# A change to a kernel

A Trainium2 kernel in raw Bass for eight cores. Each change is traced through the code before it is run; then its result is given, and at the end why.

## The inputs

The reference program's inputs, by name, type and shape, before any split over the cores:

~~~text
L0_attn_x: float32 [8, 2048, 2048]
L0_attn_Wi: float32 [128, 2048]
L0_attn_Wo: float32 [2048, 128]
L0_attn_A_log: float32 [128, 16]
L0_attn_Wb: float32 [16, 128]
L0_attn_Wc: float32 [16, 128]
L0_attn_Wdt: float32 [128, 128]
L0_attn_b_dt: float32 [128]
L0_attn_Wg: float32 [128, 2048]
L0_ffn_w_norm: float32 [2048]
L0_ffn_w_gv: float32 [16384, 2048]
L0_ffn_w_out: float32 [2048, 8192]
~~~

## The kernel

This version passes the check below. Parts that the changes do not touch are left out, as marked.

~~~python
import contextlib
import itertools
import numpy as np
import concourse.bass as bass
import concourse.mybir as mybir
from concourse.bass_utils import run_bass_kernel_spmd
F32 = mybir.dt.float32
BF16 = mybir.dt.bfloat16
FP8 = mybir.dt.float8e4
FP16 = mybir.dt.float16
ALU = mybir.AluOpType
AF = mybir.ActivationFunctionType
AX = mybir.AxisListType
S = 2048
D = 2048
NSC = 128
KST = 16
H = 8192
TS = 512
NTS = S // TS
DC = D // 128
HC = H // 128
NT = S // 128
# ... lines 24 to 30 stand in the diff
NU = 2
NQS = 10
NW = 3
NSET = 2 * HC
GATE, VAL = 1, 0
PB, PD, PC, PA = range(4)
CH = (("P1", PA, "A11", "B11", True), ("P7", PD, "S3", "T3", True),
      ("P2", PB, "A12", "B21", True), ("P6", PA, "S2", "T2", False),
      ("P4", PD, "A22", "T4", False), ("P3", PC, "S4", "B22", True),
      ("P5", PA, "S1", "T1", False))
OX = (("P1", PA, "A11", "B11"), ("P7", PD, "S3", "T3"), ("P2", PB, "A12", "B21"),
      ("P4", PD, "A22", "T4"), ("P6", PA, "S2", "T2"), ("P3", PC, "S4", "B22"),
      ("P5", PA, "S1", "T1"))
FOLD = ((PA, 0, 0), (PD, 3, 1), (PB, 0, 2), (PD, 2, 3), (PA, 2, 4), (PC, 1, 5), (PA, 1, 6),
        (PA, 3, 6))
FOLD_PREV = {2: 0, 4: 3, 6: 5, 7: 1}
FOLD_END = (2, 4, 6, 7)
UOP = ("A11", "A21", "S3", "A12", "A22", "S1", "S2", "S4")
URUN = {"A11": 0, "S3": 1, "A12": 2, "A22": 3, "S2": 4, "S4": 5, "S1": 6}
WROW = {"B11": 0, "B22": 1, "B21": 2, "B12": 3, "T1": 4, "T2": 5, "T4": 6, "T3": 7}
NRUN = 32
NPAIR = 16
NUS = 11
AOP = {"A11": 0, "A12": 1, "A22": 2, "S1": 3, "S2": 4, "S3": 5, "S4": 6}
SUM, SSQ, MU, MU2, VAR, SD, RS, V1, V2, SD2, RI, GM, HM, RH, SR, SUMB = range(16)
def n_sign(jp, h, i):
    p = (0, 2, 1, 3)[i] if jp == 0 else i
    return 4 * (2 * jp + (h == VAL)) + p + 1
def n_wsum(jp, h, name):
    return 4 * (2 * jp + (h == VAL)) + {"S3": 1, "S1": 2, "S2": 3, "S4": 4}[name]
def n_prod(n, name):
    order = ("P1", "P2", "P7", "P6", "P4", "P3", "P5") if n == 0 else tuple(c[0] for c in CH)
    return 7 * n + order.index(name) + 1
def n_snap(n, name):
    return 4 * n + ("p1", "p7", "u2", "u4").index(name) + 1
def n_gate(n, v):
    return 2 * (n // 2) + v + 1
def front_loads():
    seq = [("wi",), ("wg",)] + [("xq", 0, c) for c in range(4)] + [("wo",)]
    g = [0]
    def act(n=1):
        for _ in range(n):
            if g[0] < 2 * HC - 2:
                seq.append(("act", g[0]))
                g[0] += 1
    def dve(keep=False):
        if g[0] < 2 * HC - (0 if keep else 2):
            seq.append(("keep" if keep else "dve", g[0]))
            g[0] += 1
    act(2)
    for t in range(NSTEP + 22):
        q, k = divmod(t, KST)
        if t < NSTEP and q + 1 < NTS and k in (1, 3, 5, 7):
            seq.append(("xq", q + 1, (k - 1) // 2))
        act(2 if t < NSTEP and t % 4 == 3 else 1)
        if t >= NSTEP + 8:
            dve()
    for _ in range(NTS):
        dve()
        act()
    while g[0] < 2 * HC - 2:
        act()
        dve()
    dve(True)
    dve(True)
    return seq
ABS_SETS = 44
def out_jobs(n):
    if n == ABS_SETS - 2:
        return 2 * HC - 6 * (ABS_SETS // 2 - 1)
    if n % 2:
        return 1 if n < ABS_SETS - 2 or n in (61, 77, 93, 109, 117) else 0
    if n >= NSET - 2:
        return 0
    return 5 if n < ABS_SETS else 3
WPASS = [int(c) for c in "00101010101010010101010101010111"]
def wpair(M):
    p = WPASS[M]
    return p, WPASS[:M].count(p)
def has_base(i):
# ... lines 111 to 134 left out
    return plan
UNIT_RUNS = [0, 0, 0, 3, 3, 3, 2, 3, 3, 2, 3, 3, 2, 3, 2]
def unit_range(r):
    a = sum(UNIT_RUNS[:r])
    return range(a, a + (UNIT_RUNS[r] if r < len(UNIT_RUNS) else 0))
def opair(G):
    return G if G < 8 else (G - 9) % 8
def n_om(r, x):
    return 7 * r + x + 1
def n_cb(r, k):
    return 8 * r + k + 1
def ulist(m):
    G, l = divmod(m, 8)
    return 2 * opair(G) + (l // 2) % 2, 4 * (G // 8) + 2 * (l // 4) + l % 2
def ustage(m):
    return m if m < 5 else (m - 5) % 3
def uturn(m):
    return 1 if m < 5 else (m - 5) // 3 + 1 + (ustage(m) < 3)
def n_ra(m):
    return m // 2 + 1
def n_rd(m):
    return (m + 1) // 2
def wslot(dp, x):
    return (0, 1, 2, 4, 5, 6, 3)[x] if dp == 0 else 7 + x
def half_loads():
    seq, o = [], 0
    for n in range(NSET):
        jp, s = divmod(n, 4)
        if n == 0:
            seq += [("gv", 0, VAL, i) for i in (0, 2, 1, 3)]
        if s in (1, 3) and jp + 1 < HC // 2:
            seq += [("gv", jp + 1, GATE if s == 1 else VAL, i) for i in range(4)]
        for i in range(out_jobs(n)):
            seq.append(("out", o))
            o += 1
    return seq
G_TILES = [(j, h) for j in range(2, HC) for h in (1, 0)] + [(0, 0), (1, 0), (0, 1), (1, 1)]
def build_program():
    nc = bass.Bass("TRN2", target_bir_lowering=False)
    st = contextlib.ExitStack()
    def din(name, shape):
        return nc.dram_tensor(name, shape, F32, kind="ExternalInput").ap()
    xq = din("xq", [NTS, 4, 128, 4 * TS])
    xn = din("xn", [NT, 128, D])
    wiT = din("wiT", [128, DC * NSC])
    wgT = din("wgT", [128, DC * NSC])
    wdtT = din("wdtT", [NSC, NSC])
    wbT = din("wbT", [NSC, KST])
    wcT = din("wcT", [NSC, KST])
    woT = din("woT", [NSC, D])
    alog = din("alog", [NSC, KST])
    bdt = din("bdt", [NSC, 1])
    wnrep = din("wnrep", [1, D])
    wgvt = din("wgvt", [HC, 2, 128, DC * 128])
    woutT = din("woutT", [HC, 128, D])
    out = nc.dram_tensor("out", [NT, 128, D], F32, kind="ExternalOutput").ap()
    u_sp = nc.dram_tensor("u_sp", [NT, HC // 2, 128, 256], F32, kind="Internal").ap()
    y_sp = nc.dram_tensor("y_sp", [NSC, S], F32, kind="Internal").ap()
    wo_sp = nc.dram_tensor("wo_sp", [NSC, D], BF16, kind="Internal").ap()
    qo_sp = nc.dram_tensor("qo_sp", [2, 8, 2, 128, 16, 256], BF16, kind="Internal").ap()
    r_sp = nc.dram_tensor("r_sp", [8, 2, 128, 4 * TS], F32, kind="Internal").ap()
    def sb(stack, name, shape, dt, side="left"):
        return stack.enter_context(nc.sbuf_tensor(name, shape, dt, side=side))
    def ps(stack, name, shape, dt=F32):
        return stack.enter_context(nc.psum_tensor(name, shape, dt))
    onesf = sb(st, "onesf", [128, 128], F32)
    identf = sb(st, "identf", [128, 128], F32)
    identb = sb(st, "identb", [128, 128], BF16)
    magn = sb(st, "magn", [128, 1], F32)
    magp = sb(st, "magp", [128, 1], F32)
    epsc = sb(st, "epsc", [128, 1], F32)
    nega = sb(st, "nega", [NSC, KST], F32)
    bdt_s = sb(st, "bdt_s", [NSC, 1], F32)
    accg = sb(st, "accg", [128, 2 * HC], F32)
    acco = sb(st, "acco", [128, 2 * HC], F32)
    red2 = sb(st, "red2", [128, 2], F32)
    wsc = sb(st, "wsc", [128, 8], F32)
    st1 = sb(st, "st1", [128, 16 * NT], F32)
    hcl = sb(st, "hcl", [128, NT], F32)
    c1c = sb(st, "c1c", [128, NT], F32)
# ... lines 215 to 223 stand in the diff
    wi_s = sb(sB, "wi_s", [128, DC * NSC], BF16, "right")
    wg_s = sb(sB, "wg_s", [128, DC * NSC], BF16, "right")
    wdt_s = sb(sB, "wdt_s", [NSC, NSC], BF16, "right")
    wdt_f = sb(sB, "wdt_f", [NSC, NSC], F32, "right")
    wbc_f = sb(sB, "wbc_f", [NSC, 2 * KST], F32, "right")
    wbc_b = sb(sB, "wbc_b", [NSC, 2 * KST], BF16, "right")
    alog_s = sb(sB, "alog_s", [NSC, KST], F32, "right")
    carry = sb(sB, "carry", [NSC, KST], F32, "right")
    zbf = sb(sB, "zbf", [NSC, 2 * TS], BF16, "right")
    gsil = sb(sB, "gsil", [NSC, 2 * TS], F32, "right")
    dt_s = sb(sB, "dt_s", [NSC, 2 * TS], F32, "right")
    w_s = sb(sB, "w_s", [NSC, 2 * TS], F32, "right")
    sp2 = sb(sB, "sp2", [NSC, TS], F32, "right")
    ak = sb(sB, "ak", [NSC, 3 * TS], F32, "right")
    uk = sb(sB, "uk", [NSC, 2 * TS], F32, "right")
    stk = sb(sB, "stk", [NSC, 2 * TS], F32, "right")
    pk = sb(sB, "pk", [NSC, 2 * TS], F32, "right")
    yf = sb(sB, "yf", [NSC, TS], F32, "right")
# ... lines 242 to 248 stand in the diff
    c1b = sb(sQ, "c1b", [128, S], F32, "right")
    sA.close()
    Tb = sb(sQ, "Tb", [128, 3 * 8 * TS], FP16, "right")
    sA = contextlib.ExitStack()
    dg = sb(sA, "dg", [128, 2 * TS], F32)
    sA.close()
    sR.close()
    sF = contextlib.ExitStack()
    wop = sb(sF, "wop", [128, NW * 7 * 1024], FP8)
    wa21 = sb(sF, "wa21", [128, 1024], FP8)
    sn = sb(sF, "sn", [128, 4 * TS], F32)
    sg = sb(sF, "sg", [128, 4 * TS], F32)
    Mx = sb(sF, "Mx", [128, S], F32)
    ub = sb(sF, "ub", [128, NU * 2 * TS], F32)
    qs = sb(sF, "qs", [128, NQS * 1024], FP8)
    sF.close()
    s2 = contextlib.ExitStack()
    lt1 = sb(s2, "lt1", [128, 4 * TS], F32)
    wqF = sb(s2, "wqF", [128, 6 * 16 * TS], FP8)
    lt0 = sb(s2, "lt0", [128, 4 * TS], F32)
    s2.close()
    sQ.close()
    pA = contextlib.ExitStack()
    pz = ps(pA, "pz", [NSC, TS])
    pg = ps(pA, "pg", [NSC, TS])
    pb = ps(pA, "pb", [NSC, TS])
    pc = ps(pA, "pc", [NSC, TS])
    py = ps(pA, "py", [NSC, TS])
    pwo = ps(pA, "pwo", [128, 2 * TS])
    ptr = ps(pA, "ptr", [128, D // 2], BF16)
    pA.close()
    pF = contextlib.ExitStack()
    pvg = ps(pF, "pvg", [128, 8 * TS])
    pF.close()
    def sem(name):
        return st.enter_context(nc.semaphore(name))
    s_small, s_wn, s_ysp, s_y0 = sem("small"), sem("wn"), sem("ysp"), sem("y0")
    s_const, s_vconst, s_wdt, s_nega0, s_nega = (sem(n) for n in (
        "const", "vconst", "wdt", "nega0", "nega"))
    rfull = [sem(f"rfull{i}") for i in range(RING)]
    rfree = [sem(f"rfree{i}") for i in range(RING)]
    xfull = [sem(f"xfull{i}") for i in range(NX)]
    s_zg, s_zb, s_gs, s_dtm, s_ln, s_dt, s_w = (sem(n) for n in (
        "zg", "zb", "gs", "dtm", "ln", "dt", "w"))
    s_ak, s_uk, s_st, s_p, s_pb, s_pc, s_yacc, s_cy = (sem(n) for n in (
        "ak", "uk", "st", "p", "pb", "pc", "yacc", "cy"))
    s_yf, s_ybf, s_pwo, s_add, s_sq, s_var, s_v2, s_rt, s_rnd, s_qb, s_ptr, s_q1 = (
        sem(n) for n in ("yf", "ybf", "pwo", "add", "sq", "var", "v2", "rt", "rnd", "qb", "ptr",
                         "q1"))
    s_T, s_dg, s_cm, s_c1, s_red, s_tot, s_mean = (sem(n) for n in (
        "T", "dg", "cm", "c1", "red", "tot", "mean"))
    s_act, s_dve, s_pool = sem("act"), sem("dve"), sem("pool")
    hfull = [sem(f"hfull{i}") for i in range(NHALF)]
    s_ts, s_tsd, s_sign, s_wsum, s_oabs, s_qo, s_so = (sem(n) for n in (
        "ts", "tsd", "sign", "wsum", "oabs", "qo", "so"))
    ufree = [sem(f"us{i}") for i in range(NU)]
    ofree = [sem(f"os{i}") for i in range(NQS)]
    s_tw, s_wnp, s_wnc = sem("tw"), sem("wnp"), sem("wnc")
    s_pr, s_sn, s_x, s_yc, s_g, s_silu, s_u, s_ua, s_mx0, s_mx = (sem(n) for n in (
        "pr", "sn", "x", "yc", "g", "silu", "u", "ua", "mx0", "mx"))
    s_ored, s_otot, s_ord = sem("ored"), sem("otot"), sem("ord")
    wfull = [sem(f"wf{i}") for i in range(14)]
    ust = [sem(f"ust{i}") for i in range(5)]
    ltin = [sem(f"lnt{i}") for i in range(2)]
    rin = [sem(f"rin{i}") for i in range(3)]
    rout = [sem(f"rout{i}") for i in range(2)]
    outd = [sem(f"out{i}") for i in range(3)]
    uin = [sem(f"uin{i}") for i in range(2)]
    uout = [sem(f"uout{i}") for i in range(2)]
    s_y0b, s_wo2, s_om, s_cb, s_yl, s_mu, s_q2d, s_us, s_tu, s_sq2, s_xl, s_last = (sem(n) for n in (
        "y0b", "wo2", "om", "cb", "yl", "mu", "q2d", "us", "tu", "sq2", "xl", "last"))
# ... lines 320 to 326 stand in the diff
    R0 = -(len(FL) - 2) % RING
    def rslot(m):
        return (R0 + m) % RING
    def rturn(m):
        return (m - (rslot(m) - R0) % RING) // RING + 1
    HL = half_loads()
    HM_ = {what: m for m, what in enumerate(HL)}
    def hslot(m):
        return (4 + m) % NHALF
    def hturn(m):
        return (m - (hslot(m) - 4) % NHALF) // NHALF + 1
    def hap(m):
        return ring[:, hslot(m) * 1024:(hslot(m) + 1) * 1024]
    def col(kind, i, n=1):
        return st1[:, kind * NT + i:kind * NT + i + n]
    def half(buf, q):
        return buf[:, (q % 2) * TS:(q % 2 + 1) * TS]
    def akb(t):
        return ak[:, (t % 3) * TS:(t % 3 + 1) * TS]
    def rs(i):
        return res[:, (i % NX) * D:(i % NX + 1) * D]
    def qbi(i):
        return qb[:, (i % 2) * D:(i % 2 + 1) * D]
    xbf = q1[:].bitcast(BF16)
    def xb(q, c):
        return xbf[:, (q * DC + 4 * c) * TS:(q * DC + 4 * c + 4) * TS]
    T_OF = (Ta, Tb)
    def bop(p, name):
        B = lambda kh, q: q1[:, ((2 * p + q) * DC + 8 * kh) * TS:
                             ((2 * p + q) * DC + 8 * kh + 8) * TS]
        if name[0] == "T" and name != "T4":
            i = int(name[1]) - 1
            return T_OF[p][:, i * 8 * TS:(i + 1) * 8 * TS]
        return {"B11": B(0, 0), "B12": B(0, 1), "T4": B(0, 1), "B21": B(1, 0),
                "B22": B(1, 1)}[name]
    def n_T(p, name):
        return 4 * p + {"T3": 1, "T1": 2, "T2": 3, "T4": 4}[name]
    def aop(jp, h, name):
        c = ((2 * jp + (h == VAL)) % NW * 7 + AOP[name]) * 1024
        return wop[:, c:c + 1024]
    def wsrc(jp, h, i):
        return wgvt[2 * jp + i // 2, h][:, (i % 2) * 1024:(i % 2 + 1) * 1024]
    def osrc(i):
        return woutT[i // 2][:, (i % 2) * 1024:(i % 2 + 1) * 1024]
    def tsrc(i):
        (p, c), k = wpair(i // 4), i % 4
        h = k in (1, 3)
        return woutT[32 * p + c + (16 if k in (1, 2) else 0)][:, h * 1024:(h + 1) * 1024]
    def qsl(i):
        return qs[:, (i % NQS) * 1024:(i % NQS + 1) * 1024]
    def n_wfree(jp, h):
        if h == GATE:
            return n_prod(4 * (jp - 2) + 3, "P5") if jp >= 2 else 0
        return n_prod(4 * (jp - 1) + 2, "P5") if jp >= 1 else 0
    def bank(h, b):
        c = ((0 if h == GATE else 4) + b) * TS
        return pvg[:, c:c + TS]
    def bank2(h, b):
        c = ((0 if h == GATE else 4) + b) * TS
        return pvg[:, c:c + 2 * TS]
    def snap_of(i):
        return sn[:, i * TS:(i + 1) * TS]
    def two(buf, v):
        return buf[:, 2 * v * TS:(2 * v + 2) * TS]
    def ubm(m):
        return ub[:, (m % NU) * 2 * TS:(m % NU + 1) * 2 * TS]
    def four(ap):
        return ap.rearrange("p (j t w) -> p j t w", j=2, t=4)
    def quarter(n, v):
        return 2 * ((n // 2) % 2) + v
    s2b = c1b
    yr, wo2 = ring[:, 3072:4096].bitcast(BF16), ring[:, 4096:5120].bitcast(BF16)
    lt2 = ring[:, 3072:5120]
    ta32 = Ta[:, 0:4 * D].bitcast(F32)
    dg2 = ta32[:, D:2 * D]
    wst = Ta[:, 6144:8192].bitcast(FP8)
    q18 = q1[:].bitcast(FP8)
    uslots = [Ta[:, 8192:10240], Ta[:, 10240:12288], Tb[:, 8192:10240], Tb[:, 10240:12288],
              Tb[:, 4096:6144], Tb[:, 6144:8192], Tb[:, 0:2048], Tb[:, 2048:4096],
              Ta[:, 0:2048], Ta[:, 4096:6144], Ta[:, 2048:4096]]
    def uop(G, name):
        return uslots[(8 * G + UOP.index(name)) % NUS]
    def wop2(i):
        o, i = (q18, i) if i < 8 else (wqF, i - 8)
        return o[:, i * 8192:(i + 1) * 8192]
    def stc(m):
        k = ustage(m)
        return ring[:, k * 1024:(k + 1) * 1024] if k < 3 else q1[
            :, 12288 + (k - 3) * 2048:12288 + (k - 2) * 2048].bitcast(F32)
    def lts(r):
        return ((lt0[:], lt1[:])[r % 2] if r < 16 else (lt0[:], lt1[:], lt2)[(r - 16) % 3])
    def ltb(r, b):
        return lts(r)[:, b * TS:(b + 1) * TS]
    def obank(r, b):
        return bank(GATE if r % 2 == 0 else VAL, b)
    def rbank(k, b):
        return bank(GATE, ((PB, PD), (PB, PC))[k][b])
    def unit_bank(t):
        return wst[:, (t % 2) * 2048:(t % 2 + 1) * 2048]
    def n_us(G, name):
        return 4 * G + {"S3": 1, "S1": 2, "S2": 3, "S4": 4}[name]
    def round_wait(e, m):
        e.wait_ge(s_q2, n_ra(m))
        if m >= 1:
            e.wait_ge(s_q2d, n_rd(m))
    def slot_wait(e, G, k):
        idx = 8 * G + k
        if idx >= NUS:
            g, name = (idx - NUS) // 8, UOP[(idx - NUS) % 8]
            if name == "A21":
                e.wait_ge(s_us, 4 * g + 2)
            else:
                e.wait_ge(s_om, n_om(2 * g + 1, URUN[name]))
        elif idx < 2:
            e.wait_ge(s_pr, n_prod(NSET - 3, "P5"))
        elif idx < 8:
            e.wait_ge(s_pr, n_prod(NSET - 1, ("P7", "P6", "P5")[idx // 2 - 1]))
        elif idx == 9:
            e.wait_ge(s_rows, 4)
        else:
            e.wait_ge(s_yr, 1 if idx == 8 else 2)
    def wn_bank(c):
        return (pwo[:, 0:TS], pwo[:, TS:2 * TS], pb[:], pc[:])[c]
    def tile_step(t):
        now = divmod(t - 16, 8) if 16 <= t < 16 + NT * 4 else (None, None)
        old = divmod(t - 24, 8) if t >= 24 and (t - 24) % 8 < 6 and (t - 24) // 8 < NT // 2 else (
            None, None)
        return now, old
    LASTS = NSTEP + 22
    def sp_program(e):
        src = {"wi": lambda w: wiT, "wg": lambda w: wgT, "wo": lambda w: woT,
               "xq": lambda w: xq[w[1], w[2]]}
        for m, what in enumerate(FL):
            if rturn(m) > 1:
                e.wait_ge(rfree[rslot(m)], rturn(m) - 1)
# ... lines 462 to 470 stand in the diff
            half_free(e, HL[m])
        for i in range(NU):
            e.wait_ge(ufree[i], 16 * sum(m % NU == i for m in range(HC)))
        for m in range(3):
            load_u(e, m)
        e.dma_start(out=wo2, in_=wo_sp).then_inc(s_wo2, 16)
        for i in range(118, 128):
            e.wait_ge(ofree[i % NQS], 16 * n_all(i))
        load_x(e, 0)
        e.wait_ge(s_pr, n_prod(NSET - 3, "P5"))
        load_w(e, 0, 0, 0)
        e.dma_start(out=ta32[:, 0:1024], in_=y_sp[:, 0:1024]).then_inc(s_y0, 16)
        load_w(e, 0, 0, 1)
        for m in (3, 4):
            load_u(e, m)
        load_w(e, 0, 0, 2)
        e.dma_start(out=ta32[:, 1024:2048], in_=y_sp[:, 1024:2048]).then_inc(s_y0b, 16)
        e.wait_ge(s_pr, n_prod(NSET - 1, "P1"))
        load_w(e, 0, 0, 3)
        e.wait_ge(s_pr, n_prod(NSET - 1, "P2"))
        load_w(e, 0, 0, 4)
        for m in range(5, 8):
            load_u(e, m)
        e.wait_ge(s_pr, n_prod(NSET - 1, "P4"))
        load_w(e, 0, 0, 5)
        round_wait(e, 4)
        load_w(e, 0, 0, 6)
        e.wait_ge(s_pr, n_prod(NSET - 1, "P3"))
        load_w(e, 0, 1, 0)
        e.wait_ge(s_pr, n_prod(NSET - 1, "P5"))
        load_x(e, 1)
        load_w(e, 0, 1, 1)
        e.wait_ge(s_x, NSET)
        e.wait_ge(s_yc, NSET)
        load_w(e, 0, 1, 2)
        load_u(e, 8)
        e.wait_ge(s_mx, NSET)
        load_w(e, 0, 1, 3)
        load_u(e, 9)
        e.wait_ge(s_tr2, 2)
        load_w(e, 0, 1, 4)
        e.wait_ge(s_ua, NSET)
        for i in range(NU):
            e.wait_ge(ufree[i], 16 * sum(m % NU == i for m in range(NSET)))
        load_w(e, 0, 1, 5)
        load_w(e, 0, 1, 6)
        load_u(e, 10)
        for m in (11, 12):
            load_u(e, m)
        load_x(e, 2)
        for m in range(13, 19):
            load_u(e, m)
        load_u(e, 19)
        load_x(e, 3)
        for m in range(20, 23):
            load_u(e, m)
        for r in range(3, 14):
            load_u(e, 4 * r + 11)
            load_u(e, 4 * r + 12)
            load_x(e, r + 1)
            load_u(e, 4 * r + 13)
            load_u(e, 4 * r + 14)
        load_u(e, 67)
        w_again(e, 14, 0)
        load_u(e, 68)
        w_again(e, 14, 1)
        load_x(e, 15)
        w_again(e, 14, 2)
        load_u(e, 69)
        w_again(e, 14, 3)
        load_u(e, 70)
        w_again(e, 14, 4)
        w_again(e, 14, 5)
        load_u(e, 71)
        w_again(e, 14, 6)
        load_u(e, 72)
        w_again(e, 15, 0)
        load_u(e, 73)
        w_again(e, 15, 1)
        load_u(e, 74)
# ... lines 551 to 620 left out
    def pe_program(e):
        def zg_mm(q, c):
            m = FM[("xq", q, c)]
            e.wait_ge(rfree[rslot(m)], rturn(m))
            if c == 0:
                if q == 0:
                    e.wait_ge(rfree[rslot(1)], rturn(1))
# ... lines 628 to 646 left out
        def wo_mm(i, h):
# ... lines 648 to 650 left out
            if i == 0 and h == 0:
                m = FM[("wo",)]
                e.wait_ge(rfree[rslot(m)], rturn(m))
# ... lines 654 to 660 left out
        def trans(i, h):
# ... lines 662 to 665 left out
            for k in range(8):
                r = e.transpose(ptr[:, k * 128:(k + 1) * 128],
                                qbi(i)[:, (8 * h + k) * 128:(8 * h + k + 1) * 128], identb[:])
            r.then_inc(s_ptr, 1)
# ... lines 670 to 683 left out
        for t in range(LASTS):
# ... lines 685 to 701 left out
            (g, s), (go, so) = tile_step(t)
# ... lines 703 to 712 left out
            if go is not None:
                a, b = 2 * go, 2 * go + 1
                if 1 <= so < 5:
                    trans(*((a, 0), (a, 1), (b, 0), (b, 1))[so - 1])
# ... lines 717 to 858 left out
    def dve_program(e):
# ... lines 860 to 868 left out
        def cast(what, o):
            m = FM[what]
            e.wait_ge(rfull[rslot(m)], 16 * rturn(m))
            e.tensor_copy(out=o, in_=rap[rslot(m)]).then_inc(rfree[rslot(m)], 1)
        def abs_tile(kind):
# ... lines 874 to 878 left out
            e.wait_ge(rfull[rslot(m)], 16 * rturn(m))
            r = e.tensor_reduce(out=accg[:, i:i + 1], in_=rap[rslot(m)], axis=AX.X, op=ALU.add,
                                apply_absolute_value=True)
            if kind == "dve":
                r.then_inc(rfree[rslot(m)], 1)
            else:
                keep_n.append(mark(r))
        g_order = [(m, w[1]) for m, w in enumerate(FL) if w[0] in ("dve", "keep")]
# ... lines 887 to 943 left out
        def add_res(i, h):
            r = rs(i)[:, h * 1024:(h + 1) * 1024]
# ... lines 946 to 950 left out
        def mean(i0):
# ... lines 952 to 954 left out
            done(e.tensor_scalar_mul(out=c(MU), in0=c(SUM), scalar1=1.0 / D))
            done(e.tensor_mul(out=c(MU2), in0=c(MU), in1=c(MU)))
        def stats(i0):
            c = lambda k: col(k, i0, 2)
            e.wait_ge(s_sq, i0 + 2)
            e.scalar_tensor_tensor(out=c(VAR), in0=c(SSQ), scalar=1.0 / D, in1=c(MU2),
# ... lines 961 to 968 left out
        def g_of(i):
            if i == 0:
                e.wait_ge(s_wnc, 4)
            e.wait_ge(s_sq, i + 1)
            done(e.scalar_tensor_tensor(out=rs(i), in0=rs(i), scalar=col(MU, i), in1=wnb[:],
                                        op0=ALU.subtract, op1=ALU.mult))
            g_marks[i] = mark(e.tensor_reduce(out=col(GM, i), in_=rs(i), axis=AX.X, op=ALU.max,
# ... lines 976 to 987 left out
        def round_up(i):
            e.tensor_scalar(out=rs(i), in0=rs(i), scalar1=col(SR, i), scalar2=MAGIC, op0=ALU.mult,
# ... lines 990 to 1007 left out
        for t in range(LASTS):
# ... lines 1009 to 1013 left out
            (g, s), (go, so) = tile_step(t)
# ... lines 1015 to 1035 left out
            if go is not None and so == 0:
                round_up(2 * go + 1)
# ... lines 1038 to 1066 left out
        last_act = max(m for m, w in enumerate(FL) if w[0] == "act")
        e.wait_ge(rfree[rslot(last_act)], rturn(last_act))
# ... lines 1069 to 1071 left out
        done(e.tensor_scalar(out=wsc[:, 0:1], in0=pwo[:, 0:1], scalar1=1.0 / (2 * H * D),
# ... lines 1073 to 1136 left out
        def mean_out():
            e.wait_ge(s_otot, 1)
            e.tensor_scalar(out=wsc[:, 3:4], in0=bank(GATE, PC)[:, 0:1], scalar1=1.0 / (H * D),
# ... lines 1140 to 1259 left out
        def ln_stats(G):
# ... lines 1261 to 1266 left out
            done(e.tensor_scalar_mul(out=c(MU), in0=c(SUM), scalar1=1.0 / D))
# ... lines 1268 to 1272 left out
            e.scalar_tensor_tensor(out=c(VAR), in0=c(SSQ), scalar=1.0 / D, in1=c(MU2),
# ... lines 1274 to 1284 left out
        for i in (0, 2):
            a = ring[:, i * 1024:(i + 1) * 1024]
# ... lines 1287 to 1414 left out
            fold(r, 0)
            if ahead:
                mul(m + 2)
            if r >= 18 and r % 2 == 0:
                ln_stats(G - 1)
            fold(r, 1)
            for t in itertools.islice(todo, 1):
                unit(t)
            if r >= 18 and r % 2 == 0:
                ln_out(G - 1)
            fold(r, 2)
            if ahead:
                mul(m + 3)
                round_here(m + 3)
            fold(r, 3)
            for t in itertools.islice(todo, 1):
                unit(t)
            if ahead and r % 2:
                usum(G + 1, "S1")
                usum(G + 1, "S2")
            elif ahead:
                usum(G + 1, "S3")
            fold(r, 4)
            if ahead and r % 2:
                usum(G + 1, "S4")
            fold(r, 5)
            for t in todo:
                unit(t)
            fold(r, 6)
            if r >= 16:
                fold(r, 7)
        ln_stats(NPAIR - 1)
        ln_out(NPAIR - 1)
    def act_program(e):
        n_chain = [0]
        def done(r):
            n_chain[0] += 1
            r.then_inc(s_act, 1)
            e.wait_ge(s_act, n_chain[0])
        g_order = [(m, w[1]) for m, w in enumerate(FL) if w[0] == "act"]
        g_next = [0]
        def abs_tile(n=1):
            for _ in range(n):
                if g_next[0] >= len(g_order):
                    return
                m, i = g_order[g_next[0]]
                g_next[0] += 1
                e.wait_ge(rfull[rslot(m)], 16 * rturn(m))
                e.activation(out=rap[rslot(m)], in_=rap[rslot(m)], func=AF.Abs,
                             accum_out=accg[:, i:i + 1]).then_inc(rfree[rslot(m)], 1)
        def xload(i):
            if i < NT:
                e.dma_start(out=rs(i), in_=xn[i]).then_inc(xfull[i % NX], 16)
        def zg_out(q):
            e.wait_ge(s_zg, q + 1)
            if q >= 2:
                e.wait_ge(s_pc, 16 * (q - 1))
            e.copy(out=half(zbf, q), in_=pz[:]).then_inc(s_zb, 1)
            if q >= 2:
                e.wait_ge(s_yf, q - 1)
            e.activation(out=half(gsil, q), in_=pg[:], func=AF.Silu).then_inc(s_gs, 1)
        def softplus(q):
            d = half(dt_s, q)
            e.wait_ge(s_dtm, q + 1)
            if q == 0:
                e.wait_ge(s_small, 80)
            if q >= 2:
                e.wait_ge(s_ak, 16 * (q - 1))
            e.activation(out=d, in_=pg[:], func=AF.Relu, bias=bdt_s[:])
            if q >= 1:
                e.wait_ge(s_dt, q)
            done(e.activation(out=sp2[:], in_=pg[:], func=AF.Abs, bias=bdt_s[:]))
            r = e.activation(out=sp2[:], in_=sp2[:], func=AF.Exp, scale=-1.0)
            if q == 0:
                n_chain[0] += 1
                r.then_inc(s_act, 1)
                e.activation(out=nega[:], in_=alog_s[:], func=AF.Exp).then_inc(s_nega0, 1)
                e.wait_ge(s_act, n_chain[0])
            else:
                done(r)
# ... lines 1495 to 1503 stand in the diff
            e.wait_ge(s_v2 if k else s_var, i0 // 2 + 1)
            if i0 == 0 and k == 0:
                e.wait_ge(s_vconst, 4)
            e.activation(out=c(SD2 if k else SD), in_=c(V2 if k else VAR), func=AF.Sqrt,
                         bias=epsc[:]).then_inc(s_rt, 1)
        def round_down(i):
            e.wait_ge(s_rnd, i + 1)
            if i >= 2:
                e.wait_ge(s_ptr, 2 * (i - 2) + 2)
            e.activation(out=qbi(i), in_=rs(i), func=AF.Identity, bias=magn[:]).then_inc(s_qb, 1)
        def trans_out(i, h):
            ts, c0 = i // 4, (i % 4) * 128
            o = q1[:, (ts * DC + 8 * h) * TS:(ts * DC + 8 * h + 8) * TS].rearrange(
                "p (k w) -> p k w", k=8)[:, :, c0:c0 + 128]
            e.wait_ge(s_ptr, 2 * i + h + 1)
            e.copy(out=o, in_=ptr.ap().rearrange("p (k w) -> p k w", k=8)).then_inc(s_q1, 1)
        for i in range(NX):
            xload(i)
        e.wait_ge(s_wnp, 4)
        for c in range(4):
            e.copy(out=wnb[:, c * TS:(c + 1) * TS], in_=wn_bank(c)).then_inc(s_wnc, 1)
        zg_out(0)
        softplus(0)
        abs_tile(2)
        for t in range(LASTS):
            q, k = divmod(t, KST)
            if t < NSTEP and q + 1 < NTS:
                if k == 10:
# ... lines 1532 to 1548 stand in the diff
                    round_down(a + so)
                    e.wait_ge(s_qb, a + so + 1)
                    xload(a + so + NX)
                else:
                    trans_out(*((a, 0), (a, 1), (b, 0), (b, 1))[so - 2])
        for b in range(NTS):
            abs_tile(1)
            if b == 0:
                e.wait_ge(s_yacc, NSTEP)
                e.wait_ge(s_ysp, 16 * (NTS + 1))
            e.wait_ge(s_cm, b + 1)
            e.copy(out=c1b[:, b * TS:(b + 1) * TS], in_=(pb, pc)[b % 2][:]).then_inc(s_c1, 1)
        while g_next[0] < len(g_order):
            abs_tile(1)
        e.wait_ge(s_mean, 1)
        def sign(jp, h, i, a):
            o = aop(jp, h, ("A11", "A12", None, "A22")[i]) if i != 2 else wa21[:]
            if i == 2 and (jp, h) != (0, GATE):
                e.wait_ge(s_wsum, n_wsum(jp, h, "S1") - 4)
            if i == 0 and n_wfree(jp, h):
                e.wait_ge(s_pr, n_wfree(jp, h))
            e.activation(out=o, in_=a, func=AF.Sign, bias=magn[:], saturate=False).then_inc(
                s_sign, 1)
        n_scaled = [2]
        def tern(jp, h, i):
            n_scaled[0] += 1
            e.wait_ge(s_ts, n_scaled[0])
            sign(jp, h, i, hap(HM_[("gv", jp, h, i)]))
        def abs_out(i):
            m = HM_[("out", i)]
            e.wait_ge(hfull[hslot(m)], 16 * hturn(m))
            e.activation(out=hap(m), in_=hap(m), func=AF.Abs,
                         accum_out=acco[:, i:i + 1]).then_inc(s_oabs, 1)
        def store_base(i):
            (p, c), k = wpair(i // 4), i % 4
            e.wait_ge(s_qo, i + 1)
            e.dma_start(out=qo_sp[p, k, :, :, c, :].rearrange("d p w -> p d w"),
                        in_=qsl(i).bitcast(BF16).rearrange("p (d w) -> p d w", d=2)).then_inc(
                            ofree[i % NQS], 16)
        def store_sums(M):
            z = wpair(M)[1]
            for n, k in enumerate((0, 3, 1, 2)):
                i = 4 * M + k
                e.wait_ge(s_tw, 4 * z + n + 1)
                e.dma_start(out=qo_sp[0, 4 + k, :, :, z, :].rearrange("d p w -> p d w"),
                            in_=qsl(i).bitcast(BF16).rearrange("p (d w) -> p d w", d=2)).then_inc(
                                ofree[i % NQS], 16)
        def tern_out(i):
            m = HM_[("out", 2 * HC + i)]
            e.wait_ge(hfull[hslot(m)], 16 * hturn(m))
            if i == 0:
                e.wait_ge(s_so, 1)
            r = e.activation(out=hap(m), in_=hap(m), func=AF.Identity, scale=wsc[:, 4:5],
                             bias=magp[:])
            n_chain[0] += 1
            r.then_inc(s_act, 1)
            if i >= 1 and has_base(i - 1):
                store_base(i - 1)
            if i >= 9 and (i - 9) % 4 == 0 and WPASS[(i - 9) // 4] == 0:
                store_sums((i - 9) // 4)
            e.wait_ge(s_act, n_chain[0])
            if i >= NQS:
                e.wait_ge(ofree[i % NQS], 16 * n_before(i))
            e.activation(out=qsl(i), in_=hap(m), func=AF.Sign, bias=magn[:],
                         saturate=False).then_inc(s_qo, 1)
        SN = {"p1": (0, "P1", PA), "u2": (1, "P6", PA), "u4": (2, "P5", PA), "p7": (3, "P7", PD)}
        def snap(n, name):
            i, prod, b = SN[name]
            e.wait_ge(s_pr, n_prod(n, prod))
            if n >= 1:
                e.wait_ge(s_x if i < 2 else s_yc, n)
            e.copy(out=snap_of(i), in_=bank(1 - n % 2, b)).then_inc(s_sn, 1)
        def through(n, v):
            h, m, q = 1 - n % 2, 2 * (n // 2) + v, quarter(n, v)
            if h == GATE:
                e.wait_ge(s_g, n_gate(n, v))
                e.activation(out=two(sg, v), in_=two(sg, v), func=AF.Silu).then_inc(s_silu, 1)
            else:
                e.wait_ge(s_u, m + 1)
                e.dma_start(out=u_sp[4 * q:4 * q + 4, n // 4].rearrange("t p w -> p t w"),
# ... lines 1629 to 1647 left out
        for x, i in enumerate((0, 2, 1, 3)):
# ... lines 1649 to 1652 left out
            sign(0, GATE, i, ring[:, i * 1024:(i + 1) * 1024])
# ... lines 1654 to 1697 left out
        def squares(r, k):
# ... lines 1699 to 1707 left out
            e.activation(out=wst[:, 0:1024].bitcast(BF16), in_=ltb(r, blk), func=AF.Square,
# ... lines 1709 to 1751 left out
    def pool_program(e):
# ... lines 1753 to 1763 left out
        e.wait_ge(rfree[rslot(m)], rturn(m))
# ... lines 1765 to 1777 left out
        for t in range(LASTS):
            q, k = divmod(t, KST)
            if t < NSTEP and q + 1 < NTS and k in (1, 3, 5, 7):
                c = (k - 1) // 2
                m = FM[("xq", q + 1, c)]
                e.wait_ge(rfull[rslot(m)], 16 * rturn(m))
                e.tensor_copy(out=xb(q + 1, c), in_=rap[rslot(m)]).then_inc(rfree[rslot(m)], 1)
# ... lines 1785 to 1797 left out
        for i in (1, 3):
            scale(ring[:, i * 1024:(i + 1) * 1024])
# ... lines 1800 to 1845 left out
    st.close()
    return nc
def kernel(L0_attn_x, L0_attn_Wi, L0_attn_Wo, L0_attn_A_log, L0_attn_Wb,
# ... lines 1849 to 1856 left out
    shared = {
# ... lines 1858 to 1860 left out
        "wnrep": f(a(L0_ffn_w_norm).reshape(1, D)),
        "wgvt": f(W4.transpose(1, 0, 4, 3, 2).reshape(HC, 2, 128, DC * 128)),
        "woutT": f(a(L0_ffn_w_out).T.reshape(HC, 128, D)),
# ... lines 1864 to 1866 left out
    for b in range(B):
# ... lines 1868 to 1870 left out
        m["xn"] = f(x[b]).reshape(NT, 128, D)
        in_maps.append(m)
    res = run_bass_kernel_spmd(nc, in_maps, core_ids=list(range(B)))
    out = np.empty((B, S, D), np.float32)
    for b in range(B):
        out[b] = np.asarray(res.results[b]["out"]).reshape(S, D)
    return out
~~~

## The check

Each version is built for the chip and then run in the instruction-level simulator with its race detector on. The run must end, and the outputs must be finite and agree with the reference within bounds. A version can fail by a data race, a semaphore race, a deadlock, NaN or inf, wrong values, a read of memory that it has not written, or a refusal by the build. The simulator fills memory that was never written with NaN and refuses most reads of bytes that still belong to an earlier tile.

## Change 1, to the kernel above

~~~diff
--- before.py
+++ after.py
@@ -24,7 +24,7 @@
 EPS = 1e-5
 QB = 127.0
 MAGIC = 12582912.0
-RING = 4
+RING = 5
 NX = 4
 NSTEP = NTS * KST
 NHALF = 5
@@ -215,9 +215,12 @@
     c2c = sb(st, "c2c", [128, NT], F32)
     sQ = contextlib.ExitStack()
     q1 = sb(sQ, "q1", [128, NTS * DC * TS], FP16)
+    sW = contextlib.ExitStack()
+    ringw = sb(sW, "ringw", [128, RING * 2048], F32)
+    sW.close()
     ring = sb(sQ, "ring", [128, NHALF * 1024], F32)
     sR = contextlib.ExitStack()
-    ringb = sb(sR, "ringb", [128, 2 * 2048], F32)
+    ringb = sb(sR, "ringb", [128, RING * 2048 - NHALF * 1024], F32)
     sA = contextlib.ExitStack()
     sB = contextlib.ExitStack()
     wo_s = sb(sA, "wo_s", [NSC, D], BF16)
@@ -242,7 +245,6 @@
     ybf = sb(sA, "ybf", [NSC, 2 * TS], BF16)
     res = sb(sA, "res", [128, NX * D], F32)
     qb = sb(sA, "qb", [128, 2 * D], BF16)
-    sqj = sb(sA, "sqj", [128, D], BF16)
     wnb = sb(sA, "wnb", [128, D], F32)
     sB.close()
     Ta = sb(sQ, "Ta", [128, 3 * 8 * TS], FP16, "right")
@@ -320,7 +322,7 @@
     s_tr2, s_red2, s_dgs, s_rows, s_s2b, s_yr = (sem(n) for n in (
         "tr2", "red2", "dgs", "rows", "s2b", "yr"))
     s_q2, s_var2, s_sd2, s_fin = (sem(n) for n in ("q2", "var2", "sd2", "fin"))
-    rap = [ring[:, 0:2048], ring[:, 2048:4096], ringb[:, 0:2048], ringb[:, 2048:4096]]
+    rap = [ringw[:, i * 2048:(i + 1) * 2048] for i in range(RING)]
     FL = front_loads()
     FM = {what[:2] if what[0] in ("act", "dve", "keep") else what: m
           for m, what in enumerate(FL)}
@@ -462,9 +464,12 @@
             e.dma_start(out=rap[rslot(m)], in_=src[what[0]](what) if what[0] in src
                         else wgvt[G_TILES[what[1]]]).then_inc(rfull[rslot(m)], 16)
         for m, what in enumerate(HL):
-            if 1 <= m <= 4:
+            if m == 0:
+                k = max(k for k in range(len(FL)) if rslot(k) == 2)
+                e.wait_ge(rfree[2], rturn(k))
+            elif m <= 4:
                 e.wait_ge(s_sign, n_sign(0, GATE, hslot(m)))
-            elif m > 4:
+            else:
                 half_free(e, HL[m - NHALF])
             half_load(e, m, what)
         for m in range(len(HL) - NHALF, len(HL)):
@@ -1495,9 +1500,9 @@
             e.activation(out=sp2[:], in_=sp2[:], func=AF.Ln, bias=1.0).then_inc(s_ln, 1)
         def square(i):
             e.wait_ge(s_add, 2 * i + 2)
-            if i >= 1:
-                e.wait_ge(s_sq, i)
-            e.activation(out=sqj[:], in_=rs(i), func=AF.Square,
+            if i >= 2:
+                e.wait_ge(s_ptr, 2 * (i - 2) + 2)
+            e.activation(out=qbi(i), in_=rs(i), func=AF.Square,
                          accum_out=col(SSQ, i)).then_inc(s_sq, 1)
         def root(i0, k):
             c = lambda kind: col(kind, i0, 2)
@@ -1532,17 +1537,17 @@
                     zg_out(q + 1)
                 elif k == 11:
                     softplus(q + 1)
+            (g, s), (go, so) = tile_step(t)
+            if s == 3:
+                square(2 * g)
+            elif s == 5:
+                square(2 * g + 1)
             abs_tile(2 if t < NSTEP and t % 4 == 3 else 1)
-            (g, s), (go, so) = tile_step(t)
             if g is not None:
                 if s == 6:
                     root(2 * g, 0)
                 elif s == 7:
                     root(2 * g, 1)
-                elif s == 2:
-                    square(2 * g)
-                elif s == 4:
-                    square(2 * g + 1)
             if go is not None:
                 a, b = 2 * go, 2 * go + 1
                 if so < 2:
~~~

### Trace

1. The hunks in order.
 - `RING = 4` becomes 5: slot arithmetic, `rfull`, `rfree`.
 - A scoped `ringw` (5 × 2048 F32) is opened and closed before `ring`; `ringb` becomes 10240 − 5120 = 5120 F32.
 - `sqj` (2048 BF16) goes.
 - `rap` becomes five slices of `ringw`.
 - SP: half load 0 waits on `rfree[2]`; loads 1 to 4 and later keep their waits.
 - `square` writes `qbi(i)` and waits on `s_ptr` instead of `s_sq`.
 - The squares move from s = 2, 4 after `abs_tile` to s = 3, 5 before it.

2. Space. `ringb` goes from 16384 to 20480 bytes per partition, and `sqj` returned 4096, so the stack of `sA` ends where it did. `ringw` takes 40960 bytes at `q1`'s end, and is closed before `ring` (20480) and `ringb` (20480) take the same bytes. Two semaphores are added to roughly 150 printed, against the 256 on the core in the Trainium skill's overview, of which some are reserved. Closed.

3. Byte map. Slots 0 and 1 of `ringw` are `ring[0:4096]`. Slot 2 is `ring[4096:5120]` plus the first 1024 words of `ringb`. Slots 3 and 4 are the rest of `ringb`.

4. Slot numbers. `R0 = -(len(FL) - 2) % RING` puts load len−2 in slot 0 and len−1 in slot 1. Those are the two `keep` loads, g = 126 and 127, which `G_TILES` makes (0,1) and (1,1): the gate tiles of j = 0 and 1. `rslot` and `rturn` are generic in RING. Load m now waits for the release of m−5 instead of m−4, a weaker demand, so the longer ring adds no cycle by itself.

5. Half load 0: `hslot(0)` = 4, so it writes `ring[4096:5120]`, the first half of front slot 2. Can the DMA overwrite a live front tile? `k = max(k ... if rslot(k) == 2)` is the last load of that slot and `e.wait_ge(rfree[2], rturn(k))` waits for its consumer. Slot 2 holds no `keep` tile, so each turn yields one increment. An ACT consumer writes in place, but its increment is on that instruction. The DMA is ordered. Loads 1 to 4 target hslot 0 to 3 and wait `n_sign(0, GATE, hslot(m))`. Closed.

6. Overlays that shifted by 4 KiB. `wop` starts at `ringb`'s start: set 0 takes bytes 0 to 7 K, front slots 2 and 3. ACT waits `s_mean` first, which follows the gate reduction. `dg` now lies at `ringb` + 20 to 24 K, under the end of `wop`, `wa21` and the start of `sn`. ACT passed `e.wait_ge(s_cm, b + 1)` for b = 3 before any sign, so PE's reads of `dg` are over for ACT's writes. `qb` moves up into the place of `sqj`, nearer the start of `Tb`. The first `Tb` sum, T3 = B22 − B12 by its names, needs the last half of tile 15, hence transposes done; the lines of that wait are left out.

7. `square` into `qbi(i)`: is the buffer free? For i ≥ 2 the wait is `s_ptr >= 2*(i-2)+2`, both transposes of tile i−2. PE runs them in order (a,0), (a,1), (b,0), (b,1) at so = 1 to 4. Take g = 1, t = 24 + 3 = 27: `square(2)` needs s_ptr 2, from `trans(0,1)` at so = 2. That transpose needs `ptr` free, from `trans_out(0,0)`, which ACT issued at so = 2, one step before. At s = 5 `square(3)` needs s_ptr 4, from `trans(1,1)` at so = 4, after `trans_out(1,0)` in ACT's so = 4. Last, g = 7: `square(14)` needs 26 and `square(15)` 28, the same pattern. No cycle there.

8. WAW with `round_down(i)`, which writes `qbi(i)`: it waits `s_rnd >= i+1`, and DVE's rounding of tile i follows `g_of`, which has `e.wait_ge(s_sq, i + 1)`. The square has completed. The dropped `s_sq` wait guarded only one shared `sqj`; with two buffers `s_ptr` takes its place. BF16 output of an ACT activation to SBUF is as before. Closed.

9. Schedule. A square now follows one `trans_out` more than before, and for g = 1 and 3 at s = 3 (k = 11) also `softplus(q+1)`. `softplus` needs `s_dtm`, and `s_ak` of the previous quarter. Whether DVE's own wait for `s_sq` lies early enough in its step cannot be seen, since its loop body is left out. No cycle shows in the printed lines.

10. Names of the kept tiles. Before, `rap[0]` and `rap[1]` were `ring[:, 0:2048]` and `ring[:, 2048:4096]`, so the DMA wrote set (0, GATE) into the tensor `ring`. Now the DMA writes `out=rap[rslot(m)]`, that is `ringw[:, 0:2048]` and `ringw[:, 2048:4096]`. Who writes these bytes under the name `ring` before their first read under it?

11. The readers: Pool's `for i in (1, 3): scale(ring[:, i * 1024:(i + 1) * 1024])`, DVE's `for i in (0, 2): a = ring[:, i * 1024:(i + 1) * 1024]`, then ACT's `sign(0, GATE, i, ring[:, i * 1024:(i + 1) * 1024])`. Scaling in place would make ACT read `ring`'s own data, but scaling itself must first read the weights. Beside the scaling in place, the first writers of `ring` are the half loads. Load 0 fills only `ring[4096:5120]`; loads 1 to 4 wait for the signs of this very set. So no write under `ring` to columns 0 to 4095 precedes these reads.

12. The weights' values are physically right there, since `ringw` and `ring` share a base. But `sW.close()` ended `ringw` before `ring` was allocated, and the check refuses most reads of bytes that still belong to an earlier tile. Bytes 0 to 16383 of `ring` were last written as `ringw`. No other cross-tensor read shows in the printed code: its other aliases are views of one tensor (`xbf`, `q18`, `ta32`, `yr`, `lt2`).

13. Weighing. The waits for slot 2, `qb` and the shifted overlays close. The handover of the two kept gate tiles from `ringw` to `ring` happens on every schedule, at the first scaling read after the mean. The forecast is a refused read of another tensor's bytes. The remaining doubts are how strictly the simulator ties bytes to a name, and the unseen DVE step order.

Verdict before the run: it reads memory that it has not written, or goes out of bounds (chance of passing: 24 in 100).

### Result

The version read memory that it had not written, or went out of bounds.

~~~text
RuntimeError: Attempt to read data for sbuf tensor ring (id: 24) accessed memory that's potentially conflicting with
  - ringw (line 197, 
~~~

## Trying a fix

Steps 10 to 12 found it: tensor `ring` (id 24) is read where the kept gate tiles were written as `ringw`, whose line 197 precedes the message's cut. Writer and readers need one name. Changing slots 0 and 1 of `rap` covers every reader, including any left out; slots 2 to 4 stay `ringw`.

~~~diff
--- before.py
+++ after.py
@@ -323,5 +323,6 @@
         "tr2", "red2", "dgs", "rows", "s2b", "yr"))
     s_q2, s_var2, s_sd2, s_fin = (sem(n) for n in ("q2", "var2", "sd2", "fin"))
-    rap = [ringw[:, i * 2048:(i + 1) * 2048] for i in range(RING)]
+    rap = [ring[:, 0:2048], ring[:, 2048:4096]] + [
+        ringw[:, i * 2048:(i + 1) * 2048] for i in range(2, RING)]
     FL = front_loads()
     FM = {what[:2] if what[0] in ("act", "dve", "keep") else what: m
~~~

Both names start at the end of `q1`, so no address, semaphore or space total changes. The kept tiles are now written and read as `ring`; half load 0 writes `ring[4096:5120]` before that half is read. Slots 2 to 4 are written and read only as `ringw`. The new mix of names covers disjoint front slots. The larger risk is a fault hidden until now, such as a left-out DVE wait against the moved squares. Chance of passing: 80 in 100.

The patched version passed the check.

The run confirms that reading and writing slots 0 and 1 as `ring` satisfies the check; the patched version was not run on a chip. The patch only quiets the check: each front slot keeps its address, and no wait or transfer changes. It gives up nothing of the change. The try's claim that it covers every left-out reader could not be read off the printed lines. On that claim, the pass shows only that the run met no refused read.

## Why change 1 failed

The deciding rule comes from the check's own text: the simulator refuses most reads, under another tensor's name, of bytes that still belong to an earlier tile, even at the same address. Before the change, `rap[0]` and `rap[1]` were `ring[:, 0:2048]` and `ring[:, 2048:4096]`, so the kept tiles were written and read under one name.

Only the checker objects: by the code's layout the right weights lie at the address read. Not run on a chip.

The trace in hindsight. The forecast was right. Steps 10 to 12 decided it, and they hold. The first result settles step 13's doubt about how strictly bytes are tied to a name.

Step 12's "No other cross-tensor read shows in the printed code" holds for slot 2 too: it spans bytes of `ring` and `ringb`, but its printed front reads use `rap`, hence the writer's name, and half load 0 writes `ring[4096:5120]` under the name `ring`.

Step 6 rested partly on left-out lines for the `Tb` sums, step 9 on DVE's unseen loop. The patched version passed with the same waits and `square` placement, so the check found no fault there.

To carry over. When a buffer is re-expressed through an overlapping tensor, list every later read that still uses the old name and check that the bytes were written under that name, even where the addresses are identical.
